# A change to a kernel

A Trainium2 kernel in raw Bass. Each change is traced through the code before it is run; then its result is given, and at the end why.

## The inputs

From the reference program:

~~~python
kernel_name = 'mk_conv_seq_d4_conv_nchw384_r2_b30434'
~~~

The reference program's inputs, by name, type and shape:

~~~text
x: float32 [2, 192, 112, 112]
L0_conv_qkv_w: float32 [192, 576]
L0_conv_proj_w: float32 [192, 192]
L0_conv_proj_b: float32 [192]
L0_conv_ln1_g: float32 [192]
L0_conv_ln1_b: float32 [192]
L0_conv_ln2_g: float32 [192]
L0_conv_ln2_b: float32 [192]
L0_conv_fc1_w: float32 [192, 768]
L0_conv_fc1_b: float32 [768]
L0_conv_fc2_w: float32 [768, 192]
L0_conv_fc2_b: float32 [192]
L1_conv_fusion_w: float32 [192, 384]
L1_conv_fusion_b: float32 [192]
L1_conv_ln_w: float32 [192]
L1_conv_ln_b: float32 [192]
L2_conv_dw_w: float32 [192, 1, 7, 7]
L2_conv_dw_b: float32 [192]
L2_conv_ln_w: float32 [192]
L2_conv_ln_b: float32 [192]
L2_conv_w1: float32 [192, 768]
L2_conv_b1: float32 [768]
L2_conv_grn_gamma: float32 [768]
L2_conv_grn_beta: float32 [768]
L2_conv_w2: float32 [768, 192]
L2_conv_b2: float32 [192]
L3_conv_w_lk: float32 [192, 1, 13, 13]
L3_conv_w_b0: float32 [192, 1, 5, 5]
L3_conv_w_b1: float32 [192, 1, 7, 7]
L3_conv_w_b2: float32 [192, 1, 7, 7]
L3_conv_w_b3: float32 [192, 1, 3, 3]
L3_conv_w_b4: float32 [192, 1, 3, 3]
L3_conv_w_b5: float32 [192, 1, 3, 3]
L3_conv_bn_gamma: float32 [7, 192]
L3_conv_bn_beta: float32 [7, 192]
L3_conv_bn_mean: float32 [7, 192]
L3_conv_bn_var: float32 [7, 192]
~~~

## The kernel

This version passes the check below. Parts that the changes do not touch are left out, as marked.

~~~python
import concourse.bass as bass
from concourse import mybir
from contextlib import ExitStack
F32 = mybir.dt.float32
F32R = mybir.dt.float32r
ALU = mybir.AluOpType
ACT = mybir.ActivationFunctionType
AX = mybir.AxisListType
C = 192
KC = 2
CH = C // KC
HID = 4 * C
MC = HID // 128
IMG, BY, BX = 2, 14, 7
HW = 112
PER = BY * BX
NB = IMG * PER
NP = NB // 2
# ... lines 19 to 30 left out
class Step:
    def __init__(self, g, j, unroll):
        self.g, self.j, self.unroll = g, j, unroll
# ... lines 34 to 37 left out
    def back(self, lag):
        return Step(self.g, self.j - lag, self.unroll)
# ... lines 40 to 47 left out
    def reached(self, k):
        return not self.fixed or self.n >= k
    def inside(self, count):
        return not self.fixed or 0 <= self.n < count
    def buf(self, ring):
        return self.j % ring
    def pair(self):
        return Step(self.g, self.j // 2, self.unroll // 2)
    def turn(self, ring):
        return self.g * (self.unroll // ring) + self.j // ring
def unrolled(count, lag, body, start=0):
    for j in range(start, count + lag):
        body(Step(0, j, 2 * count))
def at_hand(eng, value):
    return value if isinstance(value, int) else eng.snap(eng.to_reg(value))
def view(ap, dims, shift=0):
    return bass.AP(ap.tensor, ap.offset + shift, [list(ap.ap[0])] + [list(d) for d in dims])
def at(ap, i):
    return ap[:, bass.ds(i, 1)].rearrange("p o c -> p (o c)")
def as_f32(ap):
    return ap.bitcast(F32)
class Scope:
    def __init__(self, nc, tag, stack):
        self.nc, self.tag, self.stack = nc, tag, stack
    def sb(self, name, shape, dtype=F32):
        return self.stack.enter_context(self.nc.sbuf_tensor(f"{self.tag}_{name}", shape, dtype))
    def parts(self, name, shape):
        return self.sb(name + "_hi", shape, F32R), self.sb(name + "_lo", shape, F32R)
    def sem(self, name):
        return self.nc.alloc_semaphore(f"{self.tag}_{name}")
    def sems(self, name, n):
        return [self.sem(f"{name}{i}") for i in range(n)]
class Placed(Scope):
    def __init__(self, nc, tag, base, plan):
        self.nc, self.tag, self.base, self.plan = nc, tag, base, plan
    def sb(self, name, shape, dtype=F32):
        return self.nc.alloc_sbuf_tensor_at(f"{self.tag}_{name}", shape, dtype, offset=self.base + self.plan[name])
ARENA = 62304
# ... lines 86 to 90 left out
class Taps:
    FIRST = 160
    def __init__(self, nc, a, d, X, s):
# ... lines 94 to 111 left out
        self.inv, self.half, self.shift = tile(KC, 7), tile(KC, 7), tile(KC, 7)
        self.bias = tile(KC)
# ... lines 114 to 117 left out
        self.done = 0
    def load(self, sp):
        a, loaded = self.a, self.q["loaded"]
        for t, name in zip(self.wt, self.names):
            sp.dma_start(t, a["L3_conv_" + name].rearrange("(k p) o y x -> p k (o y) x", k=KC)).then_inc(loaded, 16)
        sp.dma_start(self.w7, a["L2_conv_dw_w"].rearrange("(k p) o y x -> p k (o y) x", k=KC)).then_inc(loaded, 16)
        for i, name in enumerate(("gamma", "beta", "mean", "var")):
            sp.dma_start(self.bn[:, i, :, :], a["L3_conv_bn_" + name].rearrange("(k p) j -> p k j", k=KC)).then_inc(loaded, 16)
# ... lines 126 to 128 left out
        for img in range(IMG):
# ... lines 130 to 150 left out
    def then(self, dve, ins):
        self.done += 1
        ins.then_inc(self.q["chain"], 1)
        dve.wait_ge(self.q["chain"], self.done)
# ... lines 155 to 184 left out
        last = nc.vector.scalar_tensor_tensor(l, r, g, as_f32(h), ALU.mult, ALU.subtract)
# ... lines 186 to 195 left out
def attention(nc, a, d, X, PS, expanded, stack):
    s = Scope(nc, "att", stack)
    XR = 12
# ... lines 199 to 236 left out
    wloaded, ready, loaded = s.sem("wloaded"), s.sem("ready"), s.sems("loaded", 4)
# ... lines 238 to 244 left out
    HEAD, LAG = 28, 9
    taps = Taps(nc, a, d, X, s)
    with nc.Block() as block:
        @block.sync
        def _(sp):
            def body(t):
                freed = at_hand(sp, t.n - XR + 1)
                if t.reached(4):
                    sp.wait_ge(q["stats"], t.n - 3)
                if t.reached(XR):
                    sp.wait_ge(q["resid"], freed)
                sp.dma_start(x[:, t.buf(XR), :], d["x"][bass.ds(t.n, 1)].rearrange("o p c -> (o p) c")).then_inc(loaded[t.buf(4)], 16)
# ... lines 257 to 278 left out
        def _(pool):
# ... lines 280 to 290 left out
            def body(t):
# ... lines 292 to 298 left out
                both = slice(t.buf(4) - 1, t.buf(4) + 1)
# ... lines 300 to 317 left out
        def _(dve):
# ... lines 319 to 358 left out
                    nc.vector.tensor_tensor(at(X, b.n), psPJ, x[:, b.buf(XR), :], ALU.add).then_inc(q["resid"], 1)
# ... lines 360 to 392 left out
        def _(act):
            act.wait_ge(q["weights"], 2)
            act.wait_ge(ready, READY)
            def body(t):
# ... lines 397 to 422 left out
                if b.inside(NB):
# ... lines 424 to 431 left out
                    u, half = b.pair(), b.j % 2
# ... lines 433 to 440 left out
        def _(pe):
# ... lines 442 to 470 left out
            def body(t):
# ... lines 472 to 511 left out
                if b.inside(NB):
                    u, half = b.pair(), b.j % 2
# ... lines 514 to 523 left out
                if b.inside(NB):
                    u, half = b.pair(), b.j % 2
# ... lines 526 to 539 left out
                if b.inside(NB):
                    u, half = b.pair(), b.j % 2
# ... lines 542 to 550 left out
class UpWeights:
    PACKED = ((slice(0, 128), slice(0, 128), 0), (slice(0, 64), slice(128, C), 1), (slice(64, 128), slice(128, C), 1))
    def __init__(self, nc, s, psB):
        self.nc, self.psB = nc, psB
        self.wa, self.wb = s.parts("wa", [128, HID]), s.parts("wb", [128, HID])
        self.b1 = s.sb("b1", [128, MC])
        self.gb = s.sb("gb", [128, 2, 2])
        self.q = {x: s.sem(x) for x in ("loaded", "w1_ready", "shift", "high")}
    def load(self, eng, raw, w, b, g, shift):
        eng.dma_start(self.b1[:, :], b.rearrange("(m p) -> p m", m=MC)).then_inc(self.q["loaded"], 16)
        for at_, rows, slot in self.PACKED:
            eng.dma_start(raw[at_, slot, :], w[rows, :]).then_inc(self.q["loaded"], 16)
            for i, vector in enumerate((g, shift)):
                eng.dma_start(self.gb[at_, i, slot:slot + 1], vector[rows].rearrange("(p o) -> p o", o=1)).then_inc(self.q["loaded"], 16)
# ... lines 565 to 571 left out
    def ready(self, eng):
# ... lines 573 to 578 left out
    def bias(self, dve):
        dve.wait_ge(self.q["shift"], 1)
        self.nc.vector.tensor_tensor(self.b1[:, :], self.b1[:, :], self.psB, ALU.add).then_inc(self.q["w1_ready"], 1)
class NormUp:
    BANKS = MC // 2
    def __init__(self, nc, s, X, PS, eps, ring, weights):
        self.nc, self.X, self.eps, self.ring = nc, X, eps, ring
        self.wa, self.wb, self.b1 = weights.wa, weights.wb, weights.b1
        self.ident = s.sb("ident", [128, 128])
        self.st = s.sb("st", [128, ring, 6])
        self.mv = s.sb("mv", [128, ring, 2])
        self.ve = s.sb("ve", [128, ring])
        self.rs = s.sb("rs", [128, ring])
        self.small = s.sb("small", [128, 2])
        self.xn = s.sb("xn", [128, 2, C])
        self.ha = s.parts("ha", [128, 2, 256])
        self.hb = s.sb("hb", [128, 2, 256], F32R)
        self.psU = [PS[:, i, :] for i in range(self.BANKS)]
        self.psT = PS[:, 3, :]
        self.q = {x: s.sem(x) for x in ("ready", "stats", "aggr", "var_ok", "rstd", "xn_ready", "xt", "h_high", "h_ready", "up", "gelu")}
    def constants(self, pool):
        self.nc.gpsimd.memset(self.small[:, 0:1], self.eps).then_inc(self.q["ready"], 1)
        self.nc.gpsimd.memset(self.small[:, 1:2], -0.5).then_inc(self.q["ready"], 1)
        self.nc.gpsimd.memset(self.ident[:, :], 0.0).then_inc(self.q["ready"], 1)
        pool.wait_ge(self.q["ready"], 3)
        self.nc.gpsimd.affine_select(out=self.ident[:, :], in_=self.ident[:, :], compare_op=ALU.not_equal, fill=1.0, base=0,
                                     pattern=[[-1, 128]], channel_multiplier=1).then_inc(self.q["ready"], 1)
        pool.wait_ge(self.q["ready"], 4)
    def stats(self, dve, b):
        nc, q = self.nc, self.q
        nc.vector.bn_stats(out=self.st[:, b.buf(self.ring), :], in_=at(self.X, b.n)).then_inc(q["stats"], 1)
        reached = at_hand(dve, b.n + 1)
        dve.wait_ge(q["ready"], 4)
        dve.wait_ge(q["stats"], reached)
        nc.vector.bn_aggr(out=self.mv[:, b.buf(self.ring), :], in_=self.st[:, b.buf(self.ring), :]).then_inc(q["aggr"], 1)
    def rstd(self, pool, b):
# ... lines 615 to 617 left out
        nc.gpsimd.tensor_tensor(self.ve[:, one], self.mv[:, b.buf(self.ring), 1:2], self.small[:, 0:1], ALU.add).then_inc(q["var_ok"], 1)
# ... lines 619 to 621 left out
        nc.gpsimd.tensor_tensor(self.rs[:, one], self.ve[:, one], self.small[:, 1:2], ALU.pow).then_inc(q["rstd"], 1)
    def normalize(self, dve, pair):
        nc, q = self.nc, self.q
        if pair.reached(1):
            dve.wait_ge(q["xt"], pair.n)
        for b in pair.blocks():
            dve.wait_ge(q["rstd"], b.n + 1)
            one = b.buf(self.ring)
            nc.vector.tensor_scalar(self.xn[:, b.buf(2), :], at(self.X, b.n), self.mv[:, one, 0:1], self.rs[:, one:one + 1],
                                    ALU.subtract, ALU.mult).then_inc(q["xn_ready"], 1)
    def transpose(self, pe, pair, swapped=False):
        nc, q = self.nc, self.q
        pe.wait_ge(q["xn_ready"], pair.n * 2 + 2)
        if pair.reached(1):
            pe.wait_ge(q["h_ready"], pair.n)
# ... lines 637 to 643 left out
    def high(self, act, pair):
        nc, q = self.nc, self.q
        act.wait_ge(q["xt"], pair.n + 1)
        if pair.reached(2):
            act.wait_ge(q["up"], (pair.n - 1) * self.BANKS)
        nc.scalar.activation(self.ha[0][:, pair.buf(2), :], self.psT[:, 0:256], ACT.Identity)
        nc.scalar.activation(self.hb[0:64, pair.buf(2), :], self.psT[0:64, 256:512], ACT.Identity).then_inc(q["h_high"], 1)
    def low(self, dve, pair):
        nc, q = self.nc, self.q
        dve.wait_ge(q["h_high"], pair.n + 1)
        nc.vector.tensor_tensor(self.ha[1][:, pair.buf(2), :], self.psT[:, 0:256], as_f32(self.ha[0][:, pair.buf(2), :]), ALU.subtract)
        nc.vector.tensor_tensor(self.hb[64:128, pair.buf(2), :], self.psT[0:64, 256:512], as_f32(self.hb[0:64, pair.buf(2), :]),
                                ALU.subtract).then_inc(q["h_ready"], 1)
    def up(self, pe, pair):
        nc, q = self.nc, self.q
        pe.wait_ge(q["h_ready"], pair.n + 1)
        hi, lo, rest = self.ha[0][:, pair.buf(2), :], self.ha[1][:, pair.buf(2), :], self.hb[:, pair.buf(2), :]
        terms = ((self.wa[0], hi), (self.wa[1], hi), (self.wa[0], lo), (self.wb[0], rest), (self.wb[1], rest))
        for i in range(self.BANKS):
            if pair.reached(1):
                pe.wait_ge(q["gelu"], (pair.n - 1) * self.BANKS + i + 1)
            for e in range(2):
                m = slice((2 * i + e) * 128, (2 * i + e + 1) * 128)
# ... lines 667 to 679 stand in the diff
    SLAG, OPS, LAG = 5, 4, 4
    U_ROWS, V_ROWS = 9, 10
    def __init__(self, nc, a, d, X, PS, base):
        self.nc, self.a, self.d, self.X, self.PS = nc, a, d, X, PS
        s = Placed(nc, "sobel", base, SOBEL_PLAN)
        self.wf = s.sb("wf", [128, self.KT, C])
        self.bias = s.sb("bias", [self.PARTS, C])
        self.bias_r = s.sb("bias_r", [self.PARTS, 2, C], F32R)
        self.ones_r = s.sb("ones_r", [self.PARTS, 128], F32R)
        self.mean = s.sb("mean", [128, self.KT + 1])
        self.row = s.sb("row", [128, 2, C])
# ... lines 691 to 696 left out
        self.ss = s.sb("ss", [128, 2, BX])
# ... lines 698 to 700 left out
        self.loaded = s.sems("loaded", 4)
        self.q = {x: s.sem(x) for x in ("wloaded", "bzero", "bloaded", "rloaded", "ready", "wsum", "wmean", "centred", "bsum", "bmean", "bcentred", "bsplit",
# ... lines 703 to 716 left out
    def clear_bias(self, pool):
        self.nc.gpsimd.memset(self.bias[:, :], 0.0).then_inc(self.q["bzero"], 1)
    def load_bias(self, sp):
        sp.wait_ge(self.q["bzero"], 1)
        for at_ in (0, self.PARTS - 1):
            sp.dma_start(self.bias[at_:at_ + 1, :], self.a["L1_conv_fusion_b"].partition_broadcast(1)).then_inc(self.q["bloaded"], 16)
    def load_rows(self, sp):
        for i, name in enumerate(("ln_w", "ln_b")):
            sp.dma_start(self.row[:, i, :], self.a["L1_conv_" + name].partition_broadcast(128)).then_inc(self.q["rloaded"], 16)
    def load(self, sp, t):
        d, q = self.d, self.q
        img, first = t.n // BY, t.n % BY * 8
        u, v = d["u"][img, :, first:first + 9, :], d["v"][img, :, first:first + 10, :]
        parts = ((self.xu, slice(0, 128), 9, u[0:128]), (self.xm, slice(0, self.REST), 9, u[128:C]),
                 (self.xm, slice(self.REST, 128), 10, v[0:self.REST]), (self.xv, slice(0, 128), 10, v[self.REST:C]))
        for i, (tile, rows, lines, src) in enumerate(parts):
            if t.reached(1):
                sp.wait_ge(q["edges"], t.n * self.OPS - self.OPS + i + 1)
            sp.dma_start(tile[rows, 0:lines, :], src).then_inc(self.loaded[i], 16)
    def store(self, sp, t):
        sp.wait_ge(self.q["added"], t.n + 1)
        sp.dma_start(self.d["x2"][bass.ds(t.n * BX, BX)].rearrange("b p c -> p b c"),
                     self.X[:, bass.ds(t.n * BX, BX), :]).then_inc(self.q["stored"], 16)
# ... lines 740 to 749 left out
    def gpsimd(self, pool):
        nc, q = self.nc, self.q
        nc.gpsimd.memset(self.mhalf[:, :], -0.5).then_inc(q["ready"], 1)
        pool.wait_ge(q["ready"], 1)
# ... lines 754 to 781 left out
    def split_bias(self, dve):
        nc, q = self.nc, self.q
        low = slice(self.PARTS - 1, self.PARTS)
# ... lines 785 to 804 left out
        nc, q, X = self.nc, self.q, self.X
# ... lines 806 to 819 left out
                nc.vector.tensor_tensor(fb, fb, self.per_block(0), ALU.mult).then_inc(q["scaled"], 1)
# ... lines 821 to 824 left out
    def scalar(self, act, v_stored):
        nc, q = self.nc, self.q
        def squares(c, js):
# ... lines 828 to 871 left out
def mlp_and_sobel(nc, a, d, X, PS, base):
    s = Placed(nc, "mlp", base, MLP_PLAN)
    edges = Sobel(nc, a, d, X, PS, base)
    w1 = UpWeights(nc, s, PS[:, 4, 0:MC])
    n = NormUp(nc, s, X, PS, 1e-5, BX, w1)
    w2 = s.sb("w2", [128, MC, C])
    b2 = s.sb("b2", [128, C])
# ... lines 879 to 887 left out
    hid = s.sb("hid", [128, 2, MC, 256])
# ... lines 889 to 891 left out
    U, HEAD, LAG = 14, 14, 7
    with nc.Block() as block:
        @block.sync
        def _(sp):
# ... lines 896 to 899 left out
            for n_strip in range(NS):
                img, first = n_strip // BY, n_strip % BY * 8
                for k in range(KC):
                    done = n_strip * KC + k
# ... lines 904 to 920 left out
        def _(pool):
# ... lines 922 to 930 left out
                        nc.gpsimd.tensor_copy(at(X, b.n), x1[:, b.buf(2), :]).then_inc(q["kept"], 1)
# ... lines 932 to 945 left out
        def _(dve):
# ... lines 947 to 969 left out
            def along(p, k):
# ... lines 971 to 975 left out
                nc.vector.tensor_tensor(upper, upper, lower, ALU.add).then_inc(q["smooth"], 1)
                dve.wait_ge(q["smooth"], piece + 1)
                nc.vector.tensor_tensor(src[:, :, 1:HW + 1], src[:, :, 1:HW + 1], src[:, :, 2:WIDE], ALU.add).then_inc(q["smoothed"], 1)
# ... lines 979 to 981 left out
            def body(t):
# ... lines 983 to 992 left out
                if p.inside(NP):
                    if p.reached(1):
                        dve.wait_ge(q["x1t"], p.n)
                        dve.wait_ge(q["kept"], p.n * 2)
                for i in range(2):
                    if p.inside(NP):
                        b = p.blocks()[i]
                        dve.wait_ge(q["down"], b.n + 1)
                        dve.wait_ge(q["biased"], b.n + 1)
                        nc.vector.tensor_tensor(x1[:, b.buf(2), :], psD[b.buf(2)], at(X, b.n), ALU.add).then_inc(q["x1_ready"], 1)
# ... lines 1003 to 1007 left out
            dve.wait_ge(n.q["ready"], 4)
# ... lines 1009 to 1015 left out
            for j in range(2, NP + LAG):
# ... lines 1017 to 1019 left out
                if j == NP + 3:
                    edges.centre_bias(dve)
                    dve.wait_ge(n.q["up"], NP * n.BANKS)
                    edges.split_bias(dve)
                    dve.wait_ge(q["down"], NB)
# ... lines 1025 to 1029 left out
            dve.wait_ge(q["kept"], NB)
            edges.vector(dve)
        @block.scalar
        def _(act):
            w1.ready(act)
            act.wait_ge(q["sides"], 1)
            def body(t):
                p = t.back(2)
                if p.inside(NP):
                    n.high(act, p)
                p = t.back(5)
                if p.inside(NP):
                    act.wait_ge(q["x1t"], p.n + 1)
                    for i, b in enumerate(p.blocks()):
                        if b.reached(2 * BX) and b.buf(BX) == 0:
                            act.wait_ge(q["v_stored"], b.turn(BX) * (KC * 16) - KC * 16 + 16)
                        for k in range(KC):
                            dst = strip[:, b.buf(2 * BX) // BX, k, :, b.buf(BX) * 16 + 1:b.buf(BX) * 16 + 17].rearrange("p r (w c) -> p w r c", w=2)
                            src = psT1[:, (2 * i + k) * 128:(2 * i + k + 1) * 128].rearrange("p (w r c) -> p w r c", w=2, r=8)
                            last = nc.scalar.activation(dst, src, ACT.Identity)
                        last.then_inc(q["strip_ready"], 1)
                p = t.back(3)
# ... lines 1052 to 1058 stand in the diff
        def _(pe):
            pe.wait_ge(n.q["ready"], 4)
            n.transpose(pe, Step(0, 0, U))
            w1.shift_bias(pe, w1raw)
            w1.ready(pe)
            pe.wait_ge(q["w2loaded"], 32)
            def down(p, i):
                b = p.blocks()[i]
                pe.wait_ge(n.q["gelu"], p.n * n.BANKS + n.BANKS)
                if b.reached(2):
                    pe.wait_ge(q["x1_ready"], b.n - 1)
                for m in range(MC):
                    last = nc.tensor.matmul(psD[i], hid[:, p.buf(2), m, i * 128:(i + 1) * 128], w2[:, m, :], start=(m == 0), stop=(m == MC - 1))
                last.then_inc(q["down"], 1)
# ... lines 1073 to 1095 left out
            pe.wait_ge(n.q["gelu"], NP * n.BANKS)
# ... lines 1097 to 1100 left out
def depthwise(nc, tag, turn, q, loaded, wide, bias, X, PS, out, expanded, stack, a=None, w1=None):
    s = Scope(nc, tag, stack)
    U, HEAD, R, G = 8, 8, 4, 4
# ... lines 1104 to 1113 left out
    stored = s.sems("stored", 2) if out is not None else None
    w1raw = s.sb("w1raw", [128, 2, HID]) if w1 else None
    def ps(b, c):
        return PS[:, 2 * b.buf(4) + c, 0:NB]
    def toeplitz(b, h):
        return view(raw[:, b.buf(R), 0, 0:1], [[RUN[turn], 2], [GP, NROWS[turn]], [1, 16]], 16 * h)
    def copies(t, b):
        pair = bass.ds(t.n * 2, 2)
        for h in range(2):
            if tall:
                at_ = slice(64 * h, 64 * h + 64)
                yield (grid[at_, b.buf(R), :, :, :, h:h + BX].rearrange("p c i y x -> p c (i y) x"),
                       X[at_, :, pair].rearrange("p (r x) c -> p c r x", x=BX))
            else:
                for v in range(2):
                    at_ = slice(64 * h + 32 * v, 64 * h + 32 * v + 32)
# ... lines 1130 to 1132 left out
    with nc.Block() as block:
        @block.sync
        def _(sp):
            sp.dma_start(brow[:, :], bias.partition_broadcast(128)).then_inc(q["bloaded"], 16)
            sp.wait_ge(expanded, 16 * EXPANSIONS)
            def body(t):
                b = t.ahead(first)
                if w1 and t.n == 4:
                    w1.load(sp, w1raw, a["L2_conv_w1"], a["L2_conv_b1"], a["L2_conv_ln_w"], a["L2_conv_ln_b"])
                if t.reached(R):
                    sp.wait_ge(q["mats"], b.n - R + 1)
                sp.dma_start(raw[:, b.buf(R), :, :], wide[bass.ds(t.n * 2, 2)].rearrange("c p g -> p c g")).then_inc(loaded[b.buf(R)], 16)
            unrolled(CP, 0, body)
        @block.gpsimd
        def _(pool):
            lines = grid[:, :, :, :, :, :].rearrange("p r c i y x -> p (r c i y) x")
            nc.gpsimd.memset(lines[:, :, 0:BX + 1:BX], 0.0).then_inc(q["cleared"], 1)
            if tall:
                kernels = mats[:, :, :, :, :, :].rearrange("p r c h y x -> p (r c h) (y x)")
                edges = view(kernels[:, 0, 0:1], [[rows * 16, 4 * R], [22 * 16, 2], [1, 32]])
            else:
                edges = view(grid[:, 0, 0, 0, 0, 0:1], [[(BY + 1) * (BX + 1), 2 * IMG * R], [BY * (BX + 1), 2], [1, BX + 1]])
                pool.wait_ge(q["cleared"], 1)
            nc.gpsimd.memset(edges, 0.0).then_inc(q["cleared"], 1)
        @block.vector
        def _(dve):
            dve.wait_ge(q["cleared"], 2 * turn + 2)
            def body(t):
# ... lines 1161 to 1167 left out
                dve.wait_ge(loaded[b.buf(R)], b.turn(R) * 16 + 16)
# ... lines 1169 to 1177 left out
        def _(act):
            act.wait_ge(q["bloaded"], 16 * (turn + 1))
            act.wait_ge(q["cleared"], 2 * turn + 2)
            def body(t):
# ... lines 1182 to 1193 left out
                for c in range(2):
# ... lines 1195 to 1197 left out
                    else:
                        i = 2 * (p.j % 2) + c
                        dst = res[:, p.buf(4) // 2, i, :]
                        if p.reached(4) and i == 0:
                            act.wait_ge(stored[p.buf(4) // 2], p.turn(4) * 16)
                    nc.scalar.activation(dst, ps(b, c), ACT.Identity, bias=brow[:, bass.ds(p.n * 2 + c, 1)]).then_inc(q["result"], 1)
                if out is not None and p.j % 2 == 1:
                    act.wait_ge(q["result"], b.n * 2 + 2)
                    act.dma_start(out[bass.ds(p.n * 2 - 2, G)].rearrange("c p b -> p c b"), res[:, p.buf(4) // 2]).then_inc(stored[p.buf(4) // 2], 16)
# ... lines 1207 to 1211 left out
        def _(pe):
            def body(t):
# ... lines 1214 to 1218 left out
                if w1 and t.n == 16:
                    pe.wait_ge(q["result"], t.n * 2)
                    w1.shift_bias(pe, w1raw)
                if w1 and t.n == 19:
                    w1.ready(pe)
                for c in range(2):
                    if b.reached(4):
                        pe.wait_ge(q["result"], b.n * 2 + c - 7)
                    dst = ps(b, c).rearrange("p (i y x) -> p i y x", i=IMG, y=BY)
                    if tall:
                        steps = [(oy, h, 8 * (1 - oy), slice(max(0, -oy), BY - max(0, oy))) for oy in (0, -1, 1) for h in range(2)]
                    else:
                        steps = [(1 - v, h, 8 * v, slice(0, BY)) for v in range(2) for h in range(2)]
                    for i, (oy, h, row, ys) in enumerate(steps):
                        m = mats[:, b.buf(R), c, h, row:row + 8, :].rearrange("p r c -> p (r c)")
                        src = grid[:, b.buf(R), c, :, ys.start + oy:ys.stop + oy, 1 - h:1 - h + BX]
# ... lines 1235 to 1254 stand in the diff
                    sp.dma_start(d["hid"][bass.ds(b.n, 1)].rearrange("o p m t -> (o p) m t"), hid[:, p.buf(HR), :, i * 128:(i + 1) * 128])\
                        .then_inc(stored[p.buf(HR)], 16)
            unrolled(NP, 0, body)
            for j in range(HR):
                sp.wait_ge(stored[j], 32 * len(range(j, NP, HR)))
# ... lines 1260 to 1274 stand in the diff
            def body(t):
                p = t.back(1)
                if p.inside(NP):
                    n.normalize(dve, p)
                if t.inside(NP):
                    for b in t.blocks():
                        n.stats(dve, b)
                p = t.back(2)
                if p.inside(NP):
                    n.low(dve, p)
                p = t.back(4)
# ... lines 1286 to 1298 stand in the diff
        def _(act):
            w1.ready(act)
            def body(t):
                p = t.back(2)
                if p.inside(NP):
                    n.high(act, p)
                p = t.back(4)
# ... lines 1306 to 1317 stand in the diff
                    if p.reached(HR):
# ... lines 1319 to 1325 stand in the diff
            pe.wait_ge(n.q["ready"], 4)
            w1.ready(pe)
            def body(t):
                p = t.back(2)
                if p.inside(NP):
                    n.transpose(pe, p, swapped=True)
# ... lines 1332 to 1452 stand in the diff
        with ExitStack() as stack:
            attention(nc, a, d, X, PS, expanded, stack)
        nc.clear_and_free_semaphores(nc.allocated_since(used))
        nc.all_engine_barrier()
        base = nc.sbuf_base
        with nc.sbuf_tensor("arena", [128, ARENA // 4], F32):
            mlp_and_sobel(nc, a, d, X, PS, base)
        sems = Scope(nc, "dw", whole)
        convs = ({x: sems.sem(x) for x in ("bloaded", "cleared", "mats", "grid_dve", "grid_act", "conv", "result")},
                 sems.sems("loaded", 4))
        with ExitStack() as early:
# ... lines 1464 to 1478 stand in the diff
    import numpy as np
    import concourse.bacc as bacc
    from concourse.bass_utils import run_bass_kernel_spmd
    nc = bacc.Bacc("TRN2", target_bir_lowering=False, num_devices=1)
    arrays, a = {}, {}
    for name, v in inputs.items():
        v = np.asarray(v)
        if name == "x":
            v = v.reshape(IMG, C, BY, 8, BX, 2, 8).transpose(0, 2, 4, 5, 3, 6, 1).reshape(NB, 128, C)
        if name == "L1_conv_fusion_w":
# ... lines 1489 to 1493 left out
        a[name] = nc.dram_tensor("in_" + name, v.shape, mybir.dt.from_np(v.dtype), kind="ExternalInput").ap()
    out = nc.dram_tensor("out", [C, 128, NB], F32, kind="ExternalOutput").ap()
# ... lines 1496 to 1499 left out
~~~

## The check

Each version is built for the chip and then run in the instruction-level simulator with its race detector on. The run must end, and the outputs must be finite and agree with the reference within bounds. A version can fail by a data race, a semaphore race, a deadlock, NaN or inf, wrong values, a read of memory that it has not written, or a refusal by the build. The simulator fills memory that was never written with NaN and refuses most reads of bytes that still belong to an earlier tile.

## Change 1, to the kernel above

~~~diff
--- before.py
+++ after.py
@@ -667,13 +667,13 @@
                 for j, (w, h) in enumerate(terms):
                     last = nc.tensor.matmul(self.psU[i][:, e * 256:(e + 1) * 256], w[:, m], h, start=(j == 0), stop=(j == len(terms) - 1))
             last.then_inc(q["up"], 1)
-    def gelu(self, act, pair, hid):
+    def gelu(self, act, pair, place):
         nc, q = self.nc, self.q
         for i in range(self.BANKS):
             act.wait_ge(q["up"], pair.n * self.BANKS + i + 1)
             for e in range(2):
                 m = 2 * i + e
-                last = nc.scalar.activation(hid[:, m, :], self.psU[i][:, e * 256:(e + 1) * 256], ACT.Gelu, bias=self.b1[:, m:m + 1])
+                last = nc.scalar.activation(place(m), self.psU[i][:, e * 256:(e + 1) * 256], ACT.Gelu, bias=self.b1[:, m:m + 1])
             last.then_inc(q["gelu"], 1)
 class Sobel:
     KT, PARTS, REST = 3, 33, C - 128
@@ -1052,7 +1052,7 @@
                 if p.inside(NP):
                     if p.reached(2):
                         act.wait_ge(q["down"], p.n * 2 - 2)
-                    n.gelu(act, p, hid[:, p.buf(2)])
+                    n.gelu(act, p, lambda m: hid[:, p.buf(2), m, :])
             unrolled(NP, LAG, body)
             edges.scalar(act, q["v_stored"])
         @block.tensor
@@ -1235,20 +1235,126 @@
                         last = nc.tensor.matmul(dst[:, :, ys, :], m, src, start=(i == 0), stop=(i == len(steps) - 1))
                     last.then_inc(q["conv"], 1)
             unrolled(CP, 0, body)
-def hidden(nc, a, d, X, PS, w1, ss, stack):
+GRN_PLAN = {"w2": 44800, "gbv": 49408, "beta": 49472, "ones": 50272, "phalf": 50784, "tot": 50816, "gx": 50880, "mean": 50944, "scale": 50976,
+            "gain0": 51040, "row": 60256, "row_r": 61024, "ones_r": 61792, "gain1": 0}
+DOWN_PLAN = {"hi": 9216, "hid": 18432, "low": 18432, "x2": 36352, "part": 39424}
+class Gains:
+    ROWS = 33
+    FIRST = 58
+    def __init__(self, nc, a, PS, base):
+        self.nc, self.a = nc, a
+        s = Placed(nc, "grn", base, GRN_PLAN)
+        self.w2 = s.sb("w2", [128, MC, C])
+        self.gbv = s.sb("gbv", [128, 2, MC])
+        self.beta = s.sb("beta", [128, MC, self.ROWS])
+        self.ones = s.sb("ones", [128, 128])
+        self.phalf = s.sb("phalf", [128, MC])
+        self.tot = s.sb("tot", [128, IMG, MC])
+        self.gx = s.sb("gx", [128, IMG, MC])
+        self.mean = s.sb("mean", [128, IMG])
+        self.scale = s.sb("scale", [128, IMG, MC])
+        self.gain = [s.sb(f"gain{i}", [128, MC, 2, C], F32R) for i in range(IMG)]
+        self.row = s.sb("row", [self.ROWS, C])
+        self.row_r = s.sb("row_r", [self.ROWS, C], F32R)
+        self.ones_r = s.sb("ones_r", [self.ROWS, 128], F32R)
+        self.psM = [PS[:, 7, i * MC:(i + 1) * MC] for i in range(IMG)]
+        self.psC = PS[0:self.ROWS, 7, 64:64 + C]
+        self.q = {x: s.sem(x) for x in ("ready", "loaded", "beta", "const", "row", "row_high", "row_ready", "ss", "gx", "sums",
+                                        "mean", "scaled", "gain_high", "gain")}
+    def load(self, sp):
+        q = self.q
+        sp.dma_start(self.w2[:, :, :], self.a["L2_conv_w2"].rearrange("(m p) n -> p m n", m=MC)).then_inc(q["loaded"], 16)
+        sp.dma_start(self.gbv[:, 0, :], self.a["L2_conv_grn_gamma"].rearrange("(m p) -> p m", m=MC)).then_inc(q["loaded"], 16)
+        sp.dma_start(self.gbv[:, 1, :], self.a["L2_conv_grn_beta"].rearrange("(m p) -> p m", m=MC)).then_inc(q["loaded"], 16)
+        sp.wait_ge(q["ready"], 4)
+        for at_ in (0, self.ROWS - 1):
+            sp.dma_start(self.row[at_:at_ + 1, :], self.a["L2_conv_b2"].partition_broadcast(1)).then_inc(q["loaded"], 16)
+    def constants(self, pool):
+        self.nc.gpsimd.memset(self.ones[:, :], 1.0).then_inc(self.q["ready"], 1)
+        self.nc.gpsimd.memset(self.phalf[:, :], 0.5).then_inc(self.q["ready"], 1)
+        self.nc.gpsimd.memset(self.beta[:, :, :], 0.0).then_inc(self.q["ready"], 1)
+        self.nc.gpsimd.memset(self.row[:, :], 0.0).then_inc(self.q["ready"], 1)
+    def spread_beta(self, dve):
+        dve.wait_ge(self.q["ready"], 4)
+        dve.wait_ge(self.q["loaded"], 16 * 5)
+        self.nc.vector.tensor_copy(self.ones_r[:, :], self.ones[0:self.ROWS, :]).then_inc(self.q["beta"], 1)
+        self.nc.vector.tensor_copy(self.beta[:, :, 0:self.ROWS:self.ROWS - 1], view(self.gbv[:, 1, 0:1], [[1, MC], [0, 2]])).then_inc(self.q["beta"], 1)
+    def constant(self, pe):
+        pe.wait_ge(self.q["beta"], 2)
+        for m in range(MC):
+            last = self.nc.tensor.matmul(self.psC, self.beta[:, m, :], self.w2[:, m, :], start=(m == 0), stop=(m == MC - 1))
+        last.then_inc(self.q["const"], 1)
+    def add_row(self, dve):
+        dve.wait_ge(self.q["const"], 1)
+        self.nc.vector.tensor_tensor(self.row[:, :], self.psC, self.row[:, :], ALU.add).then_inc(self.q["row"], 1)
+    def high_row(self, dve):
+        dve.wait_ge(self.q["row"], 1)
+        self.nc.vector.tensor_copy(self.row_r[:, :], self.row[:, :]).then_inc(self.q["row_high"], 1)
+    def low_row(self, dve):
+        low = slice(self.ROWS - 1, self.ROWS)
+        dve.wait_ge(self.q["row_high"], 1)
+        self.nc.vector.tensor_tensor(self.row_r[low, :], self.row[low, :], as_f32(self.row_r[low, :]), ALU.subtract).then_inc(self.q["row_ready"], 1)
+    def collect(self, pool, p, part):
+        img = p.n // (NP // IMG)
+        if p.n % (NP // IMG) == 0:
+            self.nc.gpsimd.tensor_copy(self.tot[:, img, :], part).then_inc(self.q["ss"], 1)
+        else:
+            pool.wait_ge(self.q["ss"], p.n)
+            self.nc.gpsimd.tensor_tensor(self.tot[:, img, :], self.tot[:, img, :], part, ALU.add).then_inc(self.q["ss"], 1)
+    def root(self, pool, img):
+        pool.wait_ge(self.q["ss"], (img + 1) * (NP // IMG))
+        self.nc.gpsimd.tensor_tensor(self.gx[:, img, :], self.tot[:, img, :], self.phalf[:, :], ALU.pow).then_inc(self.q["gx"], 1)
+    def sums(self, pe, img):
+        pe.wait_ge(self.q["gx"], img + 1)
+        self.nc.tensor.matmul(self.psM[img], self.ones[:, :], self.gx[:, img, :], start=True, stop=True).then_inc(self.q["sums"], 1)
+    def form(self, dve, img, k):
+        nc, q = self.nc, self.q
+        mean, scale, gain = self.mean[:, img:img + 1], self.scale[:, img, :], self.gain[img]
+        if k == 0:
+            dve.wait_ge(q["sums"], img + 1)
+            nc.vector.reduce_sum(mean, self.psM[img], AX.X).then_inc(q["mean"], 1)
+        if k == 1:
+            dve.wait_ge(q["mean"], img * 3 + 1)
+            nc.vector.tensor_scalar(mean, mean, 1.0 / HID, 1e-6, ALU.mult, ALU.add).then_inc(q["mean"], 1)
+        if k == 2:
+            dve.wait_ge(q["mean"], img * 3 + 2)
+            nc.vector.reciprocal(mean, mean).then_inc(q["mean"], 1)
+        if k == 3:
+            dve.wait_ge(q["mean"], img * 3 + 3)
+            nc.vector.scalar_tensor_tensor(scale, self.gx[:, img, :], mean, self.gbv[:, 0, :], ALU.mult, ALU.mult).then_inc(q["scaled"], 1)
+        if k == 4:
+            dve.wait_ge(q["scaled"], img * 2 + 1)
+            nc.vector.tensor_scalar(scale, scale, 1.0, None, ALU.add).then_inc(q["scaled"], 1)
+        if 5 <= k < 5 + MC:
+            m = k - 5
+            dve.wait_ge(q["scaled"], img * 2 + 2)
+            nc.vector.tensor_scalar(gain[:, m, 0, :], self.w2[:, m, :], scale[:, m:m + 1], None, ALU.mult).then_inc(q["gain_high"], 1)
+        if 5 + MC <= k < 5 + 2 * MC:
+            m = k - 5 - MC
+            dve.wait_ge(q["gain_high"], img * MC + m + 1)
+            nc.vector.scalar_tensor_tensor(gain[:, m, 1, :], self.w2[:, m, :], scale[:, m:m + 1], as_f32(gain[:, m, 0, :]),
+                                           ALU.mult, ALU.subtract).then_inc(q["gain"], 1)
+def hidden(nc, a, d, X, PS, w1, g, stack):
     s = Scope(nc, "hid", stack)
     HR = 3
     n = NormUp(nc, s, X, PS, 1e-6, 4, w1)
-    hid = s.sb("hid", [128, HR, MC, 256])
+    KEPT = MC - 1
+    hid = s.sb("hid", [128, HR, KEPT, 256])
     squares = s.sb("squares", [128, MC, 256])
     part = s.sb("part", [128, 2, MC])
-    q = {x: s.sem(x) for x in ("sq_dve", "sq_act", "ss")}
+    q = {x: s.sem(x) for x in ("sq_dve", "sq_act")}
     stored = s.sems("stored", HR)
     U, HEAD, LAG = 6, 8, 5
     BY_ACT = 2
+    def place(p, m):
+        return hid[:, p.buf(HR), m, :] if m < KEPT else X[:, bass.ds(p.n * 2, 2), 0:128]
+    def two(m):
+        ap = squares[:, m, :]
+        return ap if m < KEPT else ap.rearrange("p (b t) -> p b t", b=2)
     with nc.Block() as block:
         @block.sync
         def _(sp):
+            g.load(sp)
             def body(p):
                 sp.wait_ge(n.q["gelu"], p.n * n.BANKS + n.BANKS)
                 for i, b in enumerate(p.blocks()):
@@ -1260,15 +1366,18 @@
         @block.gpsimd
         def _(pool):
             n.constants(pool)
+            g.constants(pool)
             def body(t):
                 p = t.back(5)
                 if p.inside(NP):
                     pool.wait_ge(q["sq_dve"], p.n * 4 + 4)
                     pool.wait_ge(q["sq_act"], p.n * BY_ACT + BY_ACT)
-                    nc.gpsimd.tensor_copy(at(ss, p.n), part[:, p.buf(2), :]).then_inc(q["ss"], 1)
+                    g.collect(pool, p, part[:, p.buf(2), :])
                 if t.inside(NP):
                     for b in t.blocks():
                         n.rstd(pool, b)
+                if t.n == g.FIRST - 4:
+                    g.root(pool, 0)
             unrolled(NP, LAG, body)
         @block.vector
         def _(dve):
@@ -1286,13 +1395,23 @@
                 if p.inside(NP):
                     dve.wait_ge(n.q["gelu"], p.n * n.BANKS + n.BANKS)
                     if p.reached(2):
-                        dve.wait_ge(q["ss"], p.n - 1)
+                        dve.wait_ge(g.q["ss"], p.n - 1)
                     if p.reached(1):
                         dve.wait_ge(q["sq_dve"], p.n * 4)
                     for m in range(MC - BY_ACT):
-                        y = hid[:, p.buf(HR), m, :]
+                        y = place(p, m)
                         nc.vector.scalar_tensor_tensor(squares[:, m, :], y, 1.0, y, ALU.mult, ALU.mult,
                                                        accum_out=part[:, p.buf(2), m:m + 1]).then_inc(q["sq_dve"], 1)
+                if t.n == 10:
+                    g.spread_beta(dve)
+                if t.n == 14:
+                    g.add_row(dve)
+                if t.n == 16:
+                    g.high_row(dve)
+                if t.n == 18:
+                    g.low_row(dve)
+                if t.n >= g.FIRST:
+                    g.form(dve, 0, t.n - g.FIRST)
             dve.wait_ge(n.q["ready"], 4)
             unrolled(NP, LAG, body)
         @block.scalar
@@ -1306,12 +1425,12 @@
                 if p.inside(NP):
                     act.wait_ge(n.q["gelu"], p.n * n.BANKS + n.BANKS)
                     if p.reached(2):
-                        act.wait_ge(q["ss"], p.n - 1)
+                        act.wait_ge(g.q["ss"], p.n - 1)
                     if p.reached(1):
                         act.wait_ge(q["sq_act"], p.n * BY_ACT)
                     for j in range(BY_ACT):
                         m = MC - BY_ACT + j
-                        nc.scalar.activation(squares[:, m, :], hid[:, p.buf(HR), m, :], ACT.Square,
+                        nc.scalar.activation(two(m), place(p, m), ACT.Square,
                                              accum_out=part[:, p.buf(2), m:m + 1]).then_inc(q["sq_act"], 1)
                 p = t.back(3)
                 if p.inside(NP):
@@ -1319,7 +1438,7 @@
                         act.wait_ge(stored[p.buf(HR)], p.turn(HR) * 32)
                         act.wait_ge(q["sq_dve"], (p.n - HR) * 4 + 4)
                         act.wait_ge(q["sq_act"], (p.n - HR) * BY_ACT + BY_ACT)
-                    n.gelu(act, p, hid[:, p.buf(HR)])
+                    n.gelu(act, p, lambda m: place(p, m))
             unrolled(NP, LAG, body)
         @block.tensor
         def _(pe):
@@ -1332,121 +1451,104 @@
                 p = t.back(3)
                 if p.inside(NP):
                     n.up(pe, p)
+                if t.n == 12:
+                    g.constant(pe)
+                if t.n == g.FIRST - 2:
+                    g.sums(pe, 0)
             unrolled(NP, LAG, body)
-def response_norm(nc, a, PS, ss, gain2, cvec, stack):
-    s = Scope(nc, "grn", stack)
-    w2 = s.sb("w2", [128, MC, C])
-    gbv = s.sb("gbv", [128, 2, MC])
-    beta = s.sb("beta", [128, MC, 128])
-    b2 = s.sb("b2", [128, C])
-    ones = s.sb("ones", [128, 128])
-    phalf = s.sb("phalf", [128, IMG, MC])
-    tot = s.sb("tot", [128, IMG, MC])
-    gx = s.sb("gx", [128, IMG, MC])
-    mean = s.sb("mean", [128, IMG])
-    scale = s.sb("scale", [128, IMG, MC])
-    psM = PS[:, 0, 0:IMG * MC]
-    psC = PS[:, 1, 0:C]
-    g = {x: s.sem(x) for x in ("loaded", "ready", "tot", "gx", "sums", "chain", "beta", "const")}
-    with nc.Block() as block:
-        @block.sync
-        def _(sp):
-            sp.dma_start(w2[:, :, :], a["L2_conv_w2"].rearrange("(m p) n -> p m n", m=MC)).then_inc(g["loaded"], 16)
-            sp.dma_start(gbv[:, 0, :], a["L2_conv_grn_gamma"].rearrange("(m p) -> p m", m=MC)).then_inc(g["loaded"], 16)
-            sp.dma_start(gbv[:, 1, :], a["L2_conv_grn_beta"].rearrange("(m p) -> p m", m=MC)).then_inc(g["loaded"], 16)
-            sp.dma_start(b2[:, :], a["L2_conv_b2"].partition_broadcast(128)).then_inc(g["loaded"], 16)
-        @block.gpsimd
-        def _(pool):
-            nc.gpsimd.memset(ones[:, :], 1.0).then_inc(g["ready"], 1)
-            nc.gpsimd.memset(phalf[:, :, :], 0.5).then_inc(g["ready"], 1)
-            pool.wait_ge(g["ready"], 2)
-            pool.wait_ge(g["tot"], 1)
-            nc.gpsimd.tensor_tensor(gx[:, :, :], tot[:, :, :], phalf[:, :, :], ALU.pow).then_inc(g["gx"], 1)
-        @block.tensor
-        def _(pe):
-            pe.wait_ge(g["gx"], 1)
-            nc.tensor.matmul(psM, ones[:, :], gx[:, :, :].rearrange("p i m -> p (i m)"), start=True, stop=True).then_inc(g["sums"], 1)
-            pe.wait_ge(g["loaded"], 64)
-            pe.wait_ge(g["beta"], 1)
-            for m in range(MC):
-                last = nc.tensor.matmul(psC, beta[:, m, :], w2[:, m, :], start=(m == 0), stop=(m == MC - 1))
-            last.then_inc(g["const"], 1)
-        @block.vector
-        def _(dve):
-            done = [0]
-            def then(ins):
-                done[0] += 1
-                ins.then_inc(g["chain"], 1)
-                dve.wait_ge(g["chain"], done[0])
-            nc.vector.reduce_sum(tot[:, :, :], ss[:, :, :].rearrange("p (i n) m -> p i m n", i=IMG), AX.X).then_inc(g["tot"], 1)
-            dve.wait_ge(g["loaded"], 64)
-            nc.vector.tensor_copy(beta[:, :, :], view(gbv[:, 1, 0:1], [[1, MC], [0, 128]])).then_inc(g["beta"], 1)
-            dve.wait_ge(g["sums"], 1)
-            then(nc.vector.reduce_sum(mean[:, :], psM.rearrange("p (i m) -> p i m", i=IMG), AX.X))
-            then(nc.vector.tensor_scalar(mean[:, :], mean[:, :], 1.0 / HID, 1e-6, ALU.mult, ALU.add))
-            then(nc.vector.reciprocal(mean[:, :], mean[:, :]))
-            for i in range(IMG):
-                then(nc.vector.scalar_tensor_tensor(scale[:, i, :], gx[:, i, :], mean[:, i:i + 1], gbv[:, 0, :], ALU.mult, ALU.mult))
-            then(nc.vector.tensor_scalar(scale[:, :, :], scale[:, :, :], 1.0, None, ALU.add))
-            for i in range(IMG):
-                nc.vector.tensor_tensor(gain2[:, i], w2[:, :, :], view(scale[:, i, 0:1], [[1, MC], [0, C]]), ALU.mult)
-            dve.wait_ge(g["const"], 1)
-            nc.vector.tensor_tensor(cvec[:, :], psC, b2[:, :], ALU.add)
-def project(nc, a, d, X, PS, gain2, cvec, stack):
-    s = Scope(nc, "down", stack)
-    R = BX
-    hid = s.sb("hid", [128, R, MC, 128])
-    x2 = s.sb("x2", [128, R, C])
-    hloaded, xloaded = s.sems("hloaded", R), s.sems("xloaded", R)
-    q = {x: s.sem(x) for x in ("resid", "down", "out")}
+def project(nc, a, d, X, X_low, PS, g, base):
+    s = Placed(nc, "down", base, DOWN_PLAN)
+    R, XR, HR, BANKS, LAG = 7, 4, 3, 7, 2
+    FIRST = 6
+    KEPT = MC - 1
+    hi = s.sb("hi", [128, HR, MC, 128], F32R)
+    hid = s.sb("hid", [128, R, KEPT, 128])
+    low = s.sb("low", [128, R, KEPT, 128], F32R)
+    x2 = s.sb("x2", [128, XR, C])
+    part = s.sb("part", [128, 2, C])
+    hloaded, xloaded = s.sems("hloaded", R), s.sems("xloaded", XR)
+    q = {x: s.sem(x) for x in ("high", "low", "low_kept", "down", "part", "out")}
+    def ps(b, half):
+        return PS[:, b.buf(BANKS), half * C:half * C + C]
+    def kept(b):
+        return X[:, b.n, 0:128]
     with nc.Block() as block:
         @block.sync
         def _(sp):
             def body(b):
                 if b.reached(R):
                     sp.wait_ge(q["down"], b.n - R + 1)
-                sp.dma_start(hid[:, b.buf(R)], d["hid"][bass.ds(b.n, 1)].rearrange("o p m t -> (o p) m t")).then_inc(hloaded[b.buf(R)], 16)
-                if b.reached(R):
-                    sp.wait_ge(q["out"], b.n - R + 1)
-                sp.dma_start(x2[:, b.buf(R), :], d["x2"][bass.ds(b.n, 1)].rearrange("o p c -> (o p) c")).then_inc(xloaded[b.buf(R)], 16)
+                sp.dma_start(hid[:, b.buf(R)], d["hid"][b.n]).then_inc(hloaded[b.buf(R)], 16)
+                if b.reached(XR):
+                    sp.wait_ge(q["part"], b.n - XR + 1)
+                sp.dma_start(x2[:, b.buf(XR), :], d["x2"][b.n]).then_inc(xloaded[b.buf(XR)], 16)
             unrolled(NB, 0, body)
         @block.gpsimd
         def _(pool):
+            g.root(pool, 1)
             def body(b):
-                pool.wait_ge(xloaded[b.buf(R)], b.turn(R) * 16 + 16)
-                nc.gpsimd.tensor_tensor(x2[:, b.buf(R), :], x2[:, b.buf(R), :], cvec[:, :], ALU.add).then_inc(q["resid"], 1)
+                pool.wait_ge(q["high"], b.n + 1)
+                nc.gpsimd.tensor_tensor(X_low[b.n][:, :], kept(b), as_f32(hi[:, b.buf(HR), KEPT, :]), ALU.subtract).then_inc(q["low_kept"], 1)
+            unrolled(NB, 0, body)
+        @block.scalar
+        def _(act):
+            def body(b):
+                act.wait_ge(hloaded[b.buf(R)], b.turn(R) * 16 + 16)
+                if b.reached(HR):
+                    act.wait_ge(q["down"], b.n - HR + 1)
+                nc.scalar.activation(hi[:, b.buf(HR), KEPT, :], kept(b), ACT.Identity)
+                nc.scalar.activation(hi[:, b.buf(HR), 0:KEPT, :], hid[:, b.buf(R)], ACT.Identity).then_inc(q["high"], 1)
             unrolled(NB, 0, body)
         @block.vector
         def _(dve):
-            def body(b):
-                dve.wait_ge(q["resid"], b.n + 1)
-                dve.wait_ge(q["down"], b.n + 1)
-                nc.vector.tensor_tensor(at(X, b.n), PS[:, b.buf(R), 0:C], x2[:, b.buf(R), :], ALU.add).then_inc(q["out"], 1)
-            unrolled(NB, 0, body)
+            def body(t):
+                b = t
+                if b.inside(NB):
+                    dve.wait_ge(q["high"], b.n + 1)
+                    nc.vector.tensor_tensor(low[:, b.buf(R)], hid[:, b.buf(R)], as_f32(hi[:, b.buf(HR), 0:KEPT, :]), ALU.subtract).then_inc(q["low"], 1)
+                b = t.back(LAG)
+                if b.inside(NB):
+                    dve.wait_ge(xloaded[b.buf(XR)], b.turn(XR) * 16 + 16)
+                    dve.wait_ge(q["down"], b.n + 1)
+                    nc.vector.tensor_tensor(part[:, b.buf(2), :], ps(b, 0), x2[:, b.buf(XR), :], ALU.add).then_inc(q["part"], 1)
+                    dve.wait_ge(q["part"], b.n + 1)
+                    nc.vector.tensor_tensor(X[:, b.n, :], ps(b, 1), part[:, b.buf(2), :], ALU.add).then_inc(q["out"], 1)
+                if t.n >= FIRST:
+                    g.form(dve, 1, t.n - FIRST)
+            unrolled(NB, LAG, body)
         @block.tensor
         def _(pe):
-            for img in range(IMG):
-                def body(b):
-                    b = Step(b.g, b.j + img * PER, R)
-                    pe.wait_ge(hloaded[b.buf(R)], b.turn(R) * 16 + 16)
-                    if b.reached(R):
-                        pe.wait_ge(q["out"], b.n - R + 1)
-                    for m in range(MC):
-                        last = nc.tensor.matmul(PS[:, b.buf(R), 0:C], hid[:, b.buf(R), m, :], gain2[:, img, m, :], start=(m == 0), stop=(m == MC - 1))
-                    last.then_inc(q["down"], 1)
-                unrolled(PER, 0, body)
+            pe.wait_ge(g.q["row_ready"], 1)
+            def body(b):
+                img = b.n // PER
+                if b.n == FIRST - 2:
+                    g.sums(pe, 1)
+                pe.wait_ge(g.q["gain"], (img + 1) * MC)
+                pe.wait_ge(q["low"], b.n + 1)
+                pe.wait_ge(q["low_kept"], b.n + 1)
+                if b.reached(BANKS):
+                    pe.wait_ge(q["out"], b.n - BANKS + 1)
+                both = PS[:, b.buf(BANKS), 0:2 * C]
+                for m in range(MC):
+                    rest = low[:, b.buf(R), m, :] if m < KEPT else X_low[b.n][:, :]
+                    nc.tensor.matmul(both, hi[:, b.buf(HR), m, :], g.gain[img][:, m, :, :].rearrange("p e c -> p (e c)"), start=(m == 0), stop=False)
+                    last = nc.tensor.matmul(ps(b, 0), rest, g.gain[img][:, m, 0, :], start=False, stop=False)
+                last = nc.tensor.matmul(ps(b, 0), g.ones_r[:, :], g.row_r[:, :], start=False, stop=True)
+                last.then_inc(q["down"], 1)
+            unrolled(NB, 0, body)
 def build(nc, a, out):
     d = {"x": a["x"]}
     d["u"] = nc.dram_tensor("scratch_u", [IMG, C, HW + 1, HW], F32, kind="Internal").ap()
     d["v"] = nc.dram_tensor("scratch_v", [IMG, C, HW + 2, HW], F32, kind="Internal").ap()
     d["x2"] = nc.dram_tensor("scratch_x2", [NB, 128, C], F32, kind="Internal").ap()
-    d["hid"] = nc.dram_tensor("scratch_hid", [NB, 128, MC, 128], F32, kind="Internal").ap()
+    d["hid"] = nc.dram_tensor("scratch_hid", [NB, 128, MC - 1, 128], F32, kind="Internal").ap()
     d["taps"] = nc.dram_tensor("scratch_taps", [2, C, GSZ], F32, kind="Internal").ap()
     d["wide"] = [nc.dram_tensor(f"scratch_wide{i}", [C, 128, RUN[i]], F32, kind="Internal").ap() for i in range(2)]
     d["bias"] = nc.dram_tensor("scratch_bias", [C], F32, kind="Internal").ap()
     with ExitStack() as whole:
         whole.enter_context(nc.allow_non_contiguous_dma(reason="vectors of 192 to 768 elements, once"))
         X = whole.enter_context(nc.sbuf_tensor("X", [128, NB, C], F32))
+        X_low = [nc.alloc_sbuf_tensor_at(f"X_low{b}", [128, 128], F32R, offset=nc.sbuf_base - (NB - b) * C * 4) for b in range(NB)]
         PS = whole.enter_context(nc.psum_tensor("PS", [128, 8, 512], F32))
         expanded = nc.alloc_semaphore("expanded")
         used = nc.snapshot_sems()
@@ -1464,15 +1566,12 @@
             w1 = UpWeights(nc, Scope(nc, "hidw", early), PS[:, 7, 400:400 + MC])
             with ExitStack() as stack:
                 depthwise(nc, "dw7", 0, *convs, d["wide"][0], a["L2_conv_dw_b"], X, PS, None, expanded, stack, a, w1)
-            gain2 = early.enter_context(nc.sbuf_tensor("gain2", [128, IMG, MC, C], F32))
-            cvec = early.enter_context(nc.sbuf_tensor("cvec", [128, C], F32))
-            with nc.sbuf_tensor("ss", [128, NP, MC], F32) as ss:
-                with ExitStack() as stack:
-                    hidden(nc, a, d, X, PS, w1, ss, stack)
-                with ExitStack() as stack:
-                    response_norm(nc, a, PS, ss, gain2, cvec, stack)
+            gains = Gains(nc, a, PS, base)
             with ExitStack() as stack:
-                project(nc, a, d, X, PS, gain2, cvec, stack)
+                hidden(nc, a, d, X, PS, w1, gains, stack)
+                assert nc.sbuf_base <= base + GRN_PLAN["w2"]
+        with nc.sbuf_tensor("slab", [128, ARENA // 4], F32):
+            project(nc, a, d, X, X_low, PS, gains, base)
         with ExitStack() as stack:
             depthwise(nc, "dw13", 1, *convs, d["wide"][1], d["bias"], X, PS, out, expanded, stack)
 def kernel(**inputs):
~~~

### Trace

1. Hunks in order.
 - `gelu` takes a `place(m)` callable instead of `hid`; the first caller passes `lambda m: hid[:, p.buf(2), m, :]`.
 - `response_norm` becomes `Gains`, placed at fixed offsets. It uses PSUM bank 7 and 14 semaphores.
 - `hidden`: `hid` keeps 5 of 6 chunks. Chunk 5 goes to `X[:, 2p:2p+2, 0:128]`. The sums of squares are accumulated by `collect`, and the gains of image 0 are formed in the loop.
 - `project`: split fp32r operands, `low` on the bytes of `hid`, `X_low[b]` on the bytes of `X`, 7 banks.
 - `build`: `d["hid"]` shrinks, 196 `X_low` tensors are added, and a `slab` replaces `gain2`, `cvec` and `ss`.

2. First `gelu` caller: `place(m)` is called at once, inside the iteration that bound `p`, so the slice is the old one. Closed.

3. Space. `PER` = 98, `NB` = 196, `NP` = 98.
 - `GRN_PLAN`: `w2` 44800+4608 = 49408; `gbv` ends 49456; `beta` 49472+6·33·4 = 50264; `ones` ends 50784; `phalf` 50808; `tot` 50864; `gx` 50928; `mean` 50952; `scale` 51024; `gain0` 51040+9216 = 60256; `row` 61024; `row_r` 61792; `ones_r` 62304 = `ARENA`. There is no overlap.
 - `DOWN_PLAN`: `gain1` 0..9216; `hi` 9216..18432; `hid` 7·5·512 = 17920, so 18432..36352; `x2` 3072, to 39424; `part` 1536, to 40960. That is below 44800.
 - `hidden` on the stack: weights 12288 plus 64 padded, `NormUp` about 8416, `hid` 15360, `squares` 6144, `part` 64. The total is about 42336, so `assert nc.sbuf_base <= base + GRN_PLAN["w2"]` holds with about 2.4 KB to spare.

4. Does the gelu write to `X` hit live data? `X` blocks 2p and 2p+1 are read by `bn_stats` and `normalize`. Gelu waits `up`, which follows `h_ready`, `h_high`, `xt` and `xn_ready` of that pair. Both reads are finished, and no later pair reads those blocks. Square reads chunks 4 and 5 after `gelu` reaches p·3+3; the DVE reads only chunks 0..3. Ordered.

5. Shapes. For chunk 5 gelu gives out [128,2,128] and in `[128,256]`. Square gets `two(m)`, which matches shapes; gelu does not. The element counts are 256 on both sides, and the address steps are along the partition only, so the operand is legal on the chip: dim 0 alone names partitions, as the Trainium skill's SBUF page states. Whether the builder compares dims for an activation is not shown by a printed line. This stays an open risk.

6. `Gains` constants.
 - `load` posts 5 DMAs to `loaded`; the wait is `16 * 5`, the full count. The two row DMAs follow `ready` 4, so the memset of `row` precedes them.
 - `spread_beta` (DVE t=10) fills columns 0 and 32 of `beta`; `constant` (PE t=12) waits `beta` 2 and so inherits the load of `w2`.
 - `add_row` at 14, `high_row` at 16 and `low_row` at 18 each wait on the previous count. Rows 1..31 stay zero from the memset and the zero columns, so `ones_r` over 33 rows sums high plus low. `low_row` starts both inputs at partition 32.
 - Cycle? DVE t=14 needs PE t=12, which needs DVE t=11. None.

7. `collect`: p=0 and p=49 copy; the others wait `ss` ≥ p.n, so the read-modify of `tot` is ordered. DVE and ACT reuse of `part` waits `ss` ≥ p−1, which frees pair p−2. `root(pool, 0)` at t=54 waits 49, and collect of p=48 ran at t=53. `sums` at PE t=56 and `form` k=0 at DVE t=58 follow. k runs to 44, past 16, so all six gains of image 0 exist.
 Counts: `mean` 1, 2, 3; `scaled` 1, 2; `gain_high` m+1. Each wait meets exactly the preceding increments. For image 1: 4, 5, 6; 3, 4; 6+m+1. Good.
 Bank 7: `psC` is read by the DVE long before `sums` writes, and the chain through `ss` and `gx` orders them. `hidden` otherwise uses banks 0..3.

8. `project`, first trips.
 - b=0: ACT waits `hloaded`, writes `hi[:,0,5]` from `X`, then `hi[:,0,0:5]`, and increments `high`. ScalarE is strict FIFO per the Trainium skill, so the increment covers both.
 - Pool writes `X_low[0]` after `high` 1; the DVE writes `low` over `hid` after `high` 1. Both are element-for-element in place, so nothing is read after being overwritten.
 - PE waits `low`, `low_kept`, `gain` 6 and `row_ready`. It writes 384 columns with `start` on m=0, then adds 192 columns of half 0 over bits already set.
 - DVE t=2 waits `down` 1: `part` = half 0 + `x2`, then waits `part` 1 and writes `X[:,0,:]`. PE has finished reading `X_low[0]` by then. Each add has one PSUM input.

9. Address of `X_low[b]`: `sbuf_base − (196−b)·768`, the start of row b of `X`, provided `X` ends at `sbuf_base`; 150528 is a multiple of 32. Correct.

10. Rings.
 - b=3: ACT waits `down` 1, which follows the Pool, DVE and PE reads of `hi[0]`.
 - b=7: SP waits `down` 1; PE waits `out` 1.
 - `x2` at b=4 waits `part` 1.
 - `turn` with g=0 is j//7 or j//4, so the waits are 16, 32 and on, one DMA in flight per slot.
 - `part[:, 0]` at b=2 follows, on the DVE queue, the add that read it two blocks before; that write-after-read is ordered by `dve.wait_ge(q["part"], b.n + 1)` at b=1, whose increment is on an add issued after that read.

11. Image 1: `root(pool, 1)` waits `ss` 98, already met. `sums` runs at PE b=4 in bank 7, outside 0..6. DVE t=6 waits `sums` 2 after finishing b=4's adds, which need PE b=4. `gain` reaches 12 at t=22, and PE needs it at b=98. No cycle; `gain1` lies on bytes of the finished `hidden`, outside `hi`.

12. Does the missing `stop=True` on half 1 matter? The `last_mm` flag has no observable effect, as the Trainium skill's PSUM page measures; the completion semaphore orders the read. Closed for the data.

13. Arithmetic: hi·g_hi, hi·g_lo, low·g_hi, plus the row and the residual. This is the same formula as before within split precision. The dropped low·g_lo is of second order.

14. Weighing: every count, slot and alias closes. The riskiest access is the reuse of `X` for chunk 5 and `X_low`, closed by `dve.wait_ge(q["down"], b.n + 1)` before the final write. What remains is the unmatched shape in gelu, a possible build refusal no printed line decides. The forecast is a pass.

Verdict before the run: it passes the check (chance of passing: 71 in 100).

### Result

The version passed the check. It also gave the right result on a Trainium2 chip.

## Why change 1 passed

A near version was refused by the build:

~~~text
AssertionError: SBUF tensor X_r_49 offset=16481 not aligned to 32
  line 1596, in kernel: build(nc, a, out)
  line 1552, in build: X_r = nc.alloc_sbuf_tensor_at("X_r", [128, NB, C], F32R, offset=base)
~~~

From that version to this one:

~~~diff
--- before.py
+++ after.py
@@ -1457,5 +1457,5 @@
                     g.sums(pe, 0)
             unrolled(NP, LAG, body)
-def project(nc, a, d, X, X_r, PS, g, base):
+def project(nc, a, d, X, X_low, PS, g, base):
     s = Placed(nc, "down", base, DOWN_PLAN)
     R, XR, HR, BANKS, LAG = 7, 4, 3, 7, 2
@@ -1489,5 +1489,5 @@
             def body(b):
                 pool.wait_ge(q["high"], b.n + 1)
-                nc.gpsimd.tensor_tensor(X_r[:, b.n, 0:128], kept(b), as_f32(hi[:, b.buf(HR), KEPT, :]), ALU.subtract).then_inc(q["low_kept"], 1)
+                nc.gpsimd.tensor_tensor(X_low[b.n][:, :], kept(b), as_f32(hi[:, b.buf(HR), KEPT, :]), ALU.subtract).then_inc(q["low_kept"], 1)
             unrolled(NB, 0, body)
         @block.scalar
@@ -1531,5 +1531,5 @@
                 both = PS[:, b.buf(BANKS), 0:2 * C]
                 for m in range(MC):
-                    rest = low[:, b.buf(R), m, :] if m < KEPT else X_r[:, b.n, 0:128]
+                    rest = low[:, b.buf(R), m, :] if m < KEPT else X_low[b.n][:, :]
                     nc.tensor.matmul(both, hi[:, b.buf(HR), m, :], g.gain[img][:, m, :, :].rearrange("p e c -> p (e c)"), start=(m == 0), stop=False)
                     last = nc.tensor.matmul(ps(b, 0), rest, g.gain[img][:, m, 0, :], start=False, stop=False)
@@ -1548,7 +1548,6 @@
     with ExitStack() as whole:
         whole.enter_context(nc.allow_non_contiguous_dma(reason="vectors of 192 to 768 elements, once"))
-        base = nc.sbuf_base
         X = whole.enter_context(nc.sbuf_tensor("X", [128, NB, C], F32))
-        X_r = nc.alloc_sbuf_tensor_at("X_r", [128, NB, C], F32R, offset=base)
+        X_low = [nc.alloc_sbuf_tensor_at(f"X_low{b}", [128, 128], F32R, offset=nc.sbuf_base - (NB - b) * C * 4) for b in range(NB)]
         PS = whole.enter_context(nc.psum_tensor("PS", [128, 8, 512], F32))
         expanded = nc.alloc_semaphore("expanded")
@@ -1573,5 +1572,5 @@
                 assert nc.sbuf_base <= base + GRN_PLAN["w2"]
         with nc.sbuf_tensor("slab", [128, ARENA // 4], F32):
-            project(nc, a, d, X, X_r, PS, gains, base)
+            project(nc, a, d, X, X_low, PS, gains, base)
         with ExitStack() as stack:
             depthwise(nc, "dw13", 1, *convs, d["wide"][1], d["bias"], X, PS, out, expanded, stack)
~~~

The place most easily broken is the second name for bytes of `X`. Pool writes the low part of chunk 5 in F32R over the bytes that `kept(b)` reads, and PE reads it back as `rest`. The printed line that keeps this right is `offset=nc.sbuf_base - (NB - b) * C * 4`. It is evaluated after `X` is allocated and counts back from the end of `X`, 196·768 = 150528 bytes, so block b starts at its own row, and all rows are a multiple of 32 apart (768 = 24·32).

The near version took `base = nc.sbuf_base` before `X` existed and placed `X_r` there. The message gives that offset as 16481, which is 515·32 + 1, and the builder's assertion refuses it. The allocation of `X` itself passed, so likely the allocator pads the start of `X` up to a multiple of 32; counting back from the end then lands on the padded start. The alignment rule comes from the message.

Order over the shared bytes comes from the code: `pool.wait_ge(q["high"], b.n + 1)`, `pe.wait_ge(q["low_kept"], b.n + 1)`, and `dve.wait_ge(q["down"], b.n + 1)` before `X[:, b.n, :]` is overwritten.

The trace in hindsight. The forecast was right. Step 9 decided it, with step 8 for the order; its proviso that `X` ends at `sbuf_base` was a guess, which the run supports. It checked only that 150528 is a multiple of 32, not that the end itself is.
Step 4's "the DVE reads only chunks 0..3" speaks of the squares and holds: `range(MC - BY_ACT)` = 4.
Step 10's "ACT waits `down` 1" recounts: 3 − 3 + 1 = 1.
Step 3's total of 42336 recounts from the printed allocations, if each is padded to 32 bytes; the assert held in the run.
Step 7's claim about banks 0..3 leans on left-out transpose lines.
The result settles step 5's doubt: gelu's [128,2,128] output from a 256-column input builds.

To carry over. When a raw Bass change gives bytes of an allocated tensor a second name at a fixed offset, check that the offset is derived from where the tensor was really placed, after any padding, and that it meets the builder's 32-byte alignment.
